# Conditioned pooling, attention and low-rank expert feed-forward layers with residuals

A Trainium2 kernel in raw Bass, and a series of changes to it. Each change is traced through the code, then its result is given.

The kernel handles 8 blocks of 512 tokens, each block being 16 rows of 32 tokens in four 128-partition groups. Every engine has its own program; on PE, Act and DVE it is a prologue for block 0, a step for block 1, a hardware loop over blocks 2 to 6, a step for block 7, and a tail. In one step PE runs attention for block `n`, the first expert layer and `fc1` of the second for block `n - 1`, and `final` of the second for block `n - 2`, using eight PSUM banks that are shared between stages. Act does exponentials, activations and PSUM copies, DVE does softmax statistics, transposes and residual sums, Pool does index work and elementwise passes, and DMAs load tokens and gather per-row expert weights. Explicit semaphores, compared with counts derived from the block number, supply all order between engines and guard the reuse of each bank and buffer.

## The inputs

The reference program's inputs, by name, type and shape:

~~~text
x: float32 [128, 32, 128]
itok_B_0_2: int32 [128]
itok_Sx32_0_1023: int32 [32, 32]
condB_uprev: float32 [128]
itok_B_0_7: int32 [128]
itok_B_0_15: int32 [128]
mask_SxS_bk0: bool [32, 32]
mask_Sx32_bk1: bool [32, 32]
L0_cond_W1: float32 [128, 32]
L0_cond_b1: float32 [32]
L0_cond_v: float32 [32]
L1_cond_Wq: float32 [128, 128]
L1_cond_bq: float32 [128]
L1_cond_Wk: float32 [128, 128]
L1_cond_bk: float32 [128]
L1_cond_Wv: float32 [128, 128]
L1_cond_bv: float32 [128]
L1_cond_Wo: float32 [128, 128]
L1_cond_bo: float32 [128]
L2_cond_wi: float32 [512, 128]
L2_cond_wo: float32 [128, 512]
L2_cond_common_wi_a: float32 [16, 128]
L2_cond_common_wi_b: float32 [512, 16]
L2_cond_common_wo_a: float32 [16, 512]
L2_cond_common_wo_b: float32 [128, 16]
L2_cond_experts_wi_a: float32 [8, 16, 128]
L2_cond_experts_wi_b: float32 [8, 512, 16]
L2_cond_experts_wo_a: float32 [8, 16, 512]
L2_cond_experts_wo_b: float32 [8, 128, 16]
L3_cond_fc1_w: float32 [512, 128]
L3_cond_fc1_b: float32 [512]
L3_cond_fc2_w: float32 [96, 512]
L3_cond_fc2_b: float32 [96]
L3_cond_experts_w: float32 [16, 32, 512]
L3_cond_experts_b: float32 [16, 32]
~~~

## The kernel

This version passes the check below. Parts that the changes do not touch are left out, as marked.

~~~python
from contextlib import ExitStack
import concourse.bass as bass
from concourse import mybir
F32 = mybir.dt.float32
F32R = mybir.dt.float32r
I32 = mybir.dt.int32
U8 = mybir.dt.uint8
ALU = mybir.AluOpType
ACT = mybir.ActivationFunctionType
AX = mybir.AxisListType
P = 128
B = 128
S = 32
D = 128
Q4 = P // S
G = 4
TOK = G * P
NBLK = B * S // TOK
ROWS = G * Q4
TILES = B // Q4
A0 = 32
TH = 3
H = 16
DH = D // H
HG = 4
H4 = H // HG
F = 512
FC = F // P
RANK = 16
E2 = 8
E3 = 16
PART = 32
SHARED = D - PART
SCALE = DH ** -0.5
NEG = -1e30
LAM_MAX, LAM_RATE, ALPHA = 10.0, 5.0, 2.0
# ... lines 37 to 40 left out
R_IA, R_IB, R_OA, R_OB, R_FB, R_END = 0, D, D + F, D + 2 * F, 2 * D + 2 * F, 3 * D + 2 * F
# ... lines 42 to 44 left out
EARLY = W_END + R_END + I_END
DMA_ROWS = [r for r in range(ROWS) if r % Q4 != Q4 - 1]
def cond_resid_kernel(nc, xt, xn, ints, bools, cols, attn_w, rank_w, ffn_w, fc2t, e3t, out):
    with ExitStack() as ctx:
        def sb(name, shape, dt=F32):
            return ctx.enter_context(nc.sbuf_tensor(name, shape, dt))
        def bank(name):
            return ctx.enter_context(nc.psum_tensor(name, [P, 512], F32))
        def sem(name):
            return ctx.enter_context(nc.semaphore(name))
# ... lines 55 to 71 left out
        def parts(name, shape):
            return sb(name + "_h", shape, F32R), sb(name + "_l", shape, F32R)
# ... lines 74 to 117 left out
        oT = sb("oT", [P, G, P])
        x2T = sb("x2T", [D, TOK])
        x2p = parts("x2", [D, TOK])
        lowm = sb("lowm", [P, TOK])
        lowp = parts("lowp", [P, TOK])
        outn = lowm[:, :].rearrange("p (g d) -> p g d", g=G)
        x3T = sb("x3T", [D, TOK])
        x3p = parts("x3", [D, TOK])
        x3bn = sb("x3bn", [P, 2, TOK])
        x3b, x3n = (x3bn[:, k, :] for k in range(2))
        btmp = x3bn[:, :, :].rearrange("p k (t s) -> p (k t) s", s=S)
        hT = sb("hT", [P, FC, TOK])
        hid = sb("hid", [P, FC, TOK])
        rw = sb("rw", [P, ROWS, FC, D])
        o_s = sb("o_s", [P, G, D])
        pA0, pA1, pS0, pS1, pV, pB0, pB1, pB2 = (
            bank(n) for n in ("pA0", "pA1", "pS0", "pS1", "pV", "pB0", "pB1", "pB2"))
        pS = [pS0, pS1]
        GIN = [pB1, pB2, pS0, pS1]
        WOUT = [[pB1, pA0, pB0, pB2], [pB1, pS0, pB0, pB2]]
        ld_cols, ld_ints, ld_bools, ld_scorer, ld_w1 = (
            sem("ld_cols"), sem("ld_ints"), sem("ld_bools"), sem("ld_scorer"), sem("ld_w1"))
        ld_attn, ld_rank, ld_ffn, ld_rw = sem("ld_attn"), sem("ld_rank"), sem("ld_ffn"), sem("ld_rw")
        ld_xT, ld_xN, st_out = sem("ld_xT"), sem("ld_xN"), sem("st_out")
        prep = sem("prep")
        w_high, w_low = sem("w_high"), sem("w_low")
        prep_act, prep_pe, prep_pool = sem("prep_act"), sem("prep_pe"), sem("prep_pool")
        ids_sb = sem("ids_sb")
        tables, vblk_sb, busy_sb = sem("tables"), sem("vblk_sb"), sem("busy_sb")
        h_ps, th_sb, s_ps = sem("h_ps"), sem("th_sb"), sem("s_ps")
        l0_step, l0_exp, spread_sb, pool_ps, x1_sb = (
            sem("l0_step"), sem("l0_exp"), sem("spread_sb"), sem("pool_ps"), sem("x1_sb"))
        q_ps, k_ps, v_ps = sem("q_ps"), sem("k_ps"), sem("v_ps")
        bqk_sb, q_sb, k_sb, v_sb = sem("bqk_sb"), sem("q_sb"), sem("k_sb"), sem("v_sb")
# ... lines 152 to 155 left out
        low_ps, low_sb, lowl_sb = sem("low_ps"), sem("low_sb"), sem("lowl_sb")
        hid_ps, hid_sb, rwo_sb = sem("hid_ps"), sem("hid_sb"), [sem("rwo_sb%d" % g) for g in range(G)]
        aT_ps, aT_sb, bpair_sb, weff_ps, weff_sb = (
            sem("aT_ps"), sem("aT_sb"), sem("bpair_sb"), sem("weff_ps"), sem("weff_sb"))
# ... lines 160 to 165 left out
        def at(eng, s, value):
            if isinstance(value, int) and value <= 0:
                return
            eng.wait_ge(s, value)
        N_FFN, N_RW = 2, 1 + FC
        PREP_VEC = [0]
        def bias_steps(first, last):
            n = last - first
            def by_token(x):
                return x[:, :].unsqueeze(1).to_broadcast([P, n, S])
            def by_tile(x):
                return x[:, first:last].unsqueeze(2).to_broadcast([P, n, S])
# ... lines 178 to 182 left out
        def _(sp):
            def load_xT(i):
                at(sp, x1_sb, i)
                sp.dma_start(xT[:, :], xt[i]).then_inc(ld_xT, 16)
            def load_xN(i):
                at(sp, pool_ps, i)
                sp.dma_start(xN[:, :, :], xn[i]).then_inc(ld_xN, 16)
            def load_x(i):
                load_xT(i)
                load_xN(i)
            def store(i):
                at(sp, res_sb, i + 1)
                sp.dma_start(out[i], o_s[:, :, :]).then_inc(st_out, 16)
# ... lines 196 to 210 left out
            def gather(i):
                for r in DMA_ROWS:
                    if r % Q4 == 0:
                        at(sp, out_ps, G * (i - 1) + r // Q4 + 1)
                    e = sp.value_load(e2i[0:1, bass.ds(ROWS * i + r, 1)], min_val=0, max_val=E2 - 1)
                    sp.dma_start(rwo[:, r, :, :].rearrange("p c d -> p (c d)"),
                                 weff[:, bass.ds(e, 1), :, :].rearrange("p o c d -> p (o c d)")).then_inc(rwo_sb[r // Q4], 16)
# ... lines 218 to 234 left out
        def _(pool):
            ids_made = [0]
            def step(ins):
                ids_made[0] += 1
                ins.then_inc(ids_sb, 1)
                pool.wait_ge(ids_sb, ids_made[0])
            def wrap(col, width, n):
                x, t = intf[:, col:col + width], under[:, 0:width]
                step(pool.tensor_scalar(t, x, 0.0, float(n), ALU.is_lt, ALU.mult))
                step(pool.tensor_tensor(x, x, t, ALU.add))
                step(pool.tensor_scalar(x, x, 0.0, float(n - 1), ALU.max, ALU.min))
# ... lines 246 to 262 left out
            def strength():
                pool.wait_ge(prep_act, 1)
                step(pool.tensor_scalar(lam[:, :], lam[:, :], LAM_MAX, 2.0, ALU.mult, ALU.min))
                step(pool.tensor_scalar(sparse[:, :], lam[:, :], 1.0, None, ALU.is_ge))
                step(pool.tensor_scalar(dense[:, :], lam[:, :], 1.0, None, ALU.is_lt))
                step(pool.tensor_tensor(dense[:, :], dense[:, :], lam[:, :], ALU.mult))
                assert ids_made[0] == IDS_LAM
            def third_layer_ids():
                wrap(I_E3, B, E3)
                step(pool.tensor_scalar(oh3[:, :], intf[0:E3 + 1, I_E3:I_E3 + B], cols_s[0:E3 + 1, C_E3:C_E3 + 1],
                                        None, ALU.is_equal))
                assert ids_made[0] == IDS_OH3
            def second_layer_ids():
                wrap(I_E2, B, E2)
                step(pool.tensor_copy(e2i[:, :], intf[:, I_E2:I_E2 + B]))
            def later_ids():
                step(pool.tensor_scalar(oh2[:, :], intf[:, I_E2:I_E2 + B], cols_s[:, C_E2:C_E2 + 1], ALPHA,
                                        ALU.is_equal, ALU.mult))
                step(pool.tensor_copy(e3i[:, :], intf[:, I_E3:I_E3 + B]))
                assert ids_made[0] == IDS_END
            def values_home():
                pool.memset(vb[:, :, :, :, :], 0.0).then_inc(prep_pool, 1)
                pool.wait_ge(prep_pool, 1)
                for q in range(Q4):
                    pool.memset(vb[S * q:S * q + S, :, :, q, DH:DH + 1], 1.0).then_inc(prep_pool, 1)
                pool.wait_ge(prep_pool, 1 + Q4)
# ... lines 289 to 294 left out
            def subtract_max(i, g):
                at(pool, mx_sb, G * i + g + 1)
                pool.tensor_tensor(sc[:, g % 2, :, :], sc[:, g % 2, :, :],
                                   rmax[:, g % 2, :].unsqueeze(2).to_broadcast([P, H, S]),
                                   ALU.subtract).then_inc(sub_sb, 1)
            def biased_x3(i):
                at(pool, x3l_sb, i + 1)
                at(pool, x3t_ps, i)
                pool.tensor_tensor(x3b[:, :].rearrange("p (r s) -> p r s", s=S),
                                   x3T[:, :].rearrange("p (r s) -> p r s", s=S),
                                   fbias[:, bass.ds(ROWS * i, ROWS)].unsqueeze(2).to_broadcast([P, ROWS, S]),
                                   ALU.add).then_inc(x3b_sb, 1)
            def expert_weights(i, part):
                if isinstance(i, int) and i == NBLK - 1:
# ... lines 309 to 323 left out
            def weight_lows(to, first, width, n):
                at(pool, w_high, n)
                pool.tensor_tensor(ffn_p[1][:, to:to + width], ffn_s[:, first:first + width],
                                   ffn_p[0][:, to:to + width], ALU.subtract).then_inc(w_low, 1)
            halves = cols_s[:, C_HEAD:C_HEAD + H4].rearrange("p (k o) -> p k o", k=2)
            pool.tensor_tensor(emask[:, :], halves[:, :, 0], halves[:, :, 1], ALU.add).then_inc(bpair_sb, 1)
            pool.wait_ge(bpair_sb, 1)
            pool.tensor_tensor(emask[:, :], emask[:, :], emask[:, :], ALU.add).then_inc(bpair_sb, 1)
            subtract_max(0, 0)
            subtract_max(0, 1)
# ... lines 334 to 368 left out
        def _(act):
# ... lines 370 to 372 left out
            act.wait_ge(ld_cols, 16)
            act.activation(lam[:, :], cols_s[:, C_U:C_U + TILES], ACT.Exp, scale=-LAM_RATE).then_inc(prep_act, 1)
            def tanh(i):
                at(act, h_ps, i + 1)
                act.activation(th[:, :], pV[:, 0:P], ACT.Tanh, bias=scorer_s[:, 0:1]).then_inc(th_sb, 1)
            def l0_exps(i):
                at(act, l0_step, L0_STEPS * i + 3)
                act.activation(l0e[:, :, :], l0s[:, :, :], ACT.Exp).then_inc(l0_exp, 1)
            def spread_weights(i):
                at(act, l0_step, L0_STEPS * (i + 1))
                at(act, pool_ps, i)
                for q in range(Q4):
                    k = slice(S * q, S * q + S)
                    act.activation(poolP[k, :, k], poolT[k, :, :], ACT.Copy).then_inc(spread_sb, 1)
            def queries(i):
                at(act, q_ps, i + 1)
                at(act, sc_ps, HG * i)
                act.activation(qT[:, :], pA1[:, :], ACT.Identity, bias=bqk[:, 0:1]).then_inc(q_sb, 1)
            def values(i):
                at(act, v_ps, i + 1)
                for q in range(Q4):
                    part = slice(S * q, S * q + S)
                    act.activation(vb[part, :, :, q, 0:DH].rearrange("p g h d -> p (g h) d"),
                                   pV[part, :].rearrange("p (n d) -> p n d", d=DH), ACT.Copy).then_inc(v_sb, 1)
            def exps(i, g):
                t = G * i + g
                at(act, sub_sb, t + 1)
                at(act, pt_sb, t - 1)
                act.activation(ex[:, g % 2, :, :], sc[:, g % 2, :, :], ACT.Exp).then_inc(ex_sb, 1)
            def relu(i, c):
                at(act, hid_ps, FC * i + c + 1)
                act.activation(hid[:, c, :], [pB1, pB2, pB0, pB1][c][:, :], ACT.Relu).then_inc(hid_sb, 1)
            def gelu(i, c):
                at(act, g_ps, FC * i + c + 1)
                act.activation(hT[:, c, :], GIN[c][:, :], ACT.Gelu,
                               bias=cols_s[:, C_FC1B + c:C_FC1B + c + 1]).then_inc(g_sb, 1)
            def out_rows(i):
                at(act, out_ps, G * (i + 1))
                act.activation(outn[:, :, :].rearrange("p g d -> p (g d)"), pB2[:, :], ACT.Copy).then_inc(outn_sb, 1)
            def out_factor():
                act.wait_ge(aT_ps, 1)
                act.activation(aT[:, :], pA1[:, :], ACT.Copy).then_inc(aT_sb, 1)
            def expert_out(half, j):
                act.wait_ge(weff_ps, Q4 * half + j + 1)
                act.activation(weff[:, 2 * j:2 * j + 2, 2 * half:2 * half + 2, :].rearrange("p k c d -> p c k d"),
                               WOUT[half][j][:, :].rearrange("p (c k d) -> p c k d", c=2, k=2),
                               ACT.Copy).then_inc(weff_sb, 1)
            def x2_high(i):
                at(act, x2_sb, i + 1)
                act.activation(x2p[0][:, :], x2T[:, :], ACT.Copy).then_inc(x2h_sb, 1)
            def table(n, function):
                at(act, tables, 2 * n - (2 if function is ACT.Exp else 1))
                act.activation(spare[:, :], cols_s[:, C_IOTA:C_IOTA + 1], function).then_inc(tables, 1)
            def weight_highs(to, first, width):
                act.activation(ffn_p[0][:, to:to + width], ffn_s[:, first:first + width], ACT.Copy).then_inc(w_high, 1)
            def token_major(i, ps=pB0):
                at(act, x3t_ps, i + 1)
                act.activation(x3n[:, :], ps[:, :], ACT.Copy).then_inc(x3n_sb, 1)
            def next_x():
                act.wait_ge(x1_sb, 1)
                act.dma_start(xT[:, :], xt[1]).then_inc(ld_xT, 16)
                act.wait_ge(pool_ps, 1)
                act.dma_start(xN[:, :, :], xn[1]).then_inc(ld_xN, 16)
            for hg in range(HG):
                k = slice(S * hg, S * hg + S)
                act.activation(bqk[k, :], cols_s[k, C_BQ:C_BK + HG].rearrange("p (b a) -> p a b", b=2)[:, hg, :],
                               ACT.Copy).then_inc(bqk_sb, 1)
            act.wait_ge(ld_scorer, 32)
            tanh(0)
            l0_exps(0)
            act.wait_ge(busy_sb, 2)
            spread_weights(0)
            act.wait_ge(prep, P_COUNT)
            act.activation(ltab[:, :], ctab[:, :], ACT.Ln).then_inc(prep_act, 1)
            next_x()
            act.wait_ge(bqk_sb, HG)
            queries(0)
            act.activation(spare[:, :], cols_s[:, C_IOTA:C_IOTA + 1], ACT.Exp).then_inc(prep_act, 1)
            act.wait_ge(prep_act, 3)
            act.wait_ge(prep_pool, 1 + Q4)
            values(0)
            act.wait_ge(ld_ffn, 16 * N_FFN)
            weight_highs(N_EIA, W_EIA, P + F)
            exps(0, 0)
            weight_highs(N_FC1, W_FC1, F)
            exps(0, 1)
            out_factor()
# ... lines 460 to 474 left out
            x2_high(0)
            def step_of(n, last, next_block=True):
                queries(n)
                table(n, ACT.Exp)
# ... lines 479 to 504 left out
            for c in range(FC):
                relu(NBLK - 1, c)
            out_rows(NBLK - 1)
            token_major(NBLK - 2, pA1)
            for c in range(FC):
                gelu(NBLK - 1, c)
# ... lines 511 to 513 left out
        def _(pe):
            mm = pe.matmul
            def keep_busy(n, ps, w):
                for _ in range(n):
                    mm(ps[:, :], w[:, 0:P], w[:, 0:TOK], start=True, stop=True)
            def scorer_in(i):
                at(pe, ld_xT, 16 * (i + 1))
                at(pe, x2_sb, i - 1)
                rows = xT[:, :].rearrange("p (g q s) -> p g q s", g=G, q=Q4)
                for q in range(Q4):
                    last = mm(pV[S * q:S * q + S, 0:P], w1_s[:, 0:A0], rows[:, :, q, :], start=True, stop=True)
                last.then_inc(h_ps, 1)
            def scorer_out(i):
                at(pe, th_sb, i + 1)
                at(pe, q_sb, i)
                mm(pA1[:, 0:P], vblk[:, :], th[:, :], start=True, stop=True).then_inc(s_ps, 1)
            def pooling(i):
                at(pe, ld_xN, 16 * (i + 1))
                at(pe, spread_sb, Q4 * (i + 1))
                at(pe, k_sb, i)
                for g in range(G):
                    last = mm(pA0[:, P * g:P * g + P], xN[:, g, :], poolP[:, g, :], start=True, stop=True)
                last.then_inc(pool_ps, 1)
            def project(i, ps, w, done):
                at(pe, x1_sb, i + 1)
                mm(ps[:, :], w[:, :], x1T[:, :], start=True, stop=True).then_inc(done, 1)
            def queries(i):
                project(i, pA1, wq_s, q_ps)
            def keys(i):
                project(i, pA0, wk_s, k_ps)
            def values(i):
                at(pe, th_sb, (1 if i == 0 else min(i + 2, NBLK)) if isinstance(i, int) else i + 2)
                for g in range(G):
                    last = mm(pV[:, P * g:P * g + P], x1T[:, P * g:P * g + P], wv_s[:, :], start=True, stop=True)
                last.then_inc(v_ps, 1)
            def by_head(ps):
                return ps[:, :].rearrange("p (h g t) -> p h g t", h=H4, g=G)
# ... lines 551 to 567 left out
            def weigh(i, hg):
                at(pe, pt_sb, HG * i + hg + 1)
                if hg == 0:
                    at(pe, v_sb, Q4 * (i + 1))
                if hg == 2:
                    at(pe, on_sb, HG * i + 2)
                w = Q4 * (DH + 1)
                for g in range(G):
                    for h4 in range(H4):
                        at_col = (hg % 2) * G * w + g * w
                        last = mm(pV[S * h4:S * h4 + S, at_col:at_col + w], pt[:, hg % 2, G * h4 + g, :],
                                  vb[:, g, H4 * hg + h4, :, :], start=True, stop=True)
                last.then_inc(pv_ps, 1)
            def attn_out(i):
                at(pe, o_sb, i + 1)
                mm(pV[:, :], wo_s[:, :], oT[:, :, :], start=True, stop=True).then_inc(wo_ps, 1)
            def parts3(ps, w, x, start, stop, low=None):
                mm(ps, w[0], x[0], start=start, stop=False)
                mm(ps, w[1], x[0], start=False, stop=False)
                if low is not None:
                    at(pe, *low)
                return mm(ps, w[0], x[1], start=False, stop=stop)
            def weight(first, c=0):
                return [w[:, first + P * c:first + P * c + P] for w in ffn_p]
            def chunk(pair, c):
                return [w[:, c, :] for w in pair]
            def whole(pair):
                return [w[:, :] for w in pair]
            HID = [pB1, pB2, pB0, pB1]
            def low(i):
                at(pe, x2h_sb, i + 1)
                at(pe, x3_sb, 2 * i - 1)
                parts3(pB0[:, :], weight(N_EIA), whole(x2p), True, True, (x2l_sb, i + 1)).then_inc(low_ps, 1)
            def hidden(i, c):
                if c == 1:
                    at(pe, res_sb, i - 1 if isinstance(i, int) and i == NBLK - 1 else i)
                if c == 2:
                    at(pe, x3n_sb, i - 1 if isinstance(i, int) and i == NBLK - 1 else i)
                if c == 3:
                    at(pe, hid_sb, FC * i + 1)
                parts3(HID[c][:, :], weight(N_I, c), whole(x2p), True, False)
            def hidden_expert(i, c):
                at(pe, low_sb, 2 * (i + 1))
                parts3(HID[c][:, :], weight(N_EIB, c), whole(lowp), False, True, (lowl_sb, i + 1)).then_inc(hid_ps, 1)
            def out_rows(i):
                at(pe, hid_sb, FC * (i + 1))
                for g in range(G):
                    at(pe, rwo_sb[g], 16 * len(DMA_ROWS) // G * (i + 1))
                    at(pe, rwp_sb, G * i + g + 1)
                    for c in range(FC):
                        for q in range(Q4):
                            tok = slice(P * g + S * q, P * g + S * q + S)
                            last = mm(pB2[S * q:S * q + S, P * g:P * g + P], hid[:, c, tok],
                                      rwo[:, Q4 * g + q, c, :], start=(c == 0), stop=(c == FC - 1))
                    last.then_inc(out_ps, 1)
            def out_turn(i):
                at(pe, outn_sb, i + 1)
                for g in range(G):
                    last = pe.transpose(pB0[:, P * g:P * g + P], outn[:, g, :], ident[:, :])
                last.then_inc(outT_ps, 1)
            def out_factor():
                pe.wait_ge(ld_ffn, 16 * N_FFN)
                pe.wait_ge(q_sb, 1)
                for c in range(FC):
                    last = pe.transpose(pA1[:, P * c:P * c + P], ffn_s[:, W_EOA + P * c:W_EOA + P * c + P],
                                        ident[:, :])
                last.then_inc(aT_ps, 1)
            def base_out(half, j):
                if half == 0 and j == 0:
                    pe.wait_ge(prep, P_WO)
                if half == 0 and j == 1:
                    pe.wait_ge(k_sb, 1)
                if half == 0 and j == 2:
                    pe.wait_ge(prep, P_PRODUCTS)
                if half == 0 and j == 3:
# ... lines 643 to 664 left out
            def fc1(i):
# ... lines 666 to 673 left out
                for c in range(FC - 1):
                    mm(GIN[c][:, :], weight(N_FC1, c)[0], x3p[1][:, :], start=False, stop=True).then_inc(g_ps, 1)
                parts3(GIN[FC - 1][:, :], weight(N_FC1, FC - 1), whole(x3p), True, True).then_inc(g_ps, 1)
            def token_major(i, ps=pB0):
                at(pe, x3b_sb, i + 1)
                if not (isinstance(i, int) and i >= NBLK - 2):
                    at(pe, low_sb, 2 * (i + 2) - 1)
                for g in range(G):
                    last = pe.transpose(ps[:, P * g:P * g + P], x3b[:, P * g:P * g + P], ident[:, :])
                last.then_inc(x3t_ps, 1)
            def final(i, g, ps=pB2):
                if g == 0:
                    at(pe, rw_sb, ROWS * (i + 1))
                    at(pe, g_sb, FC * (i + 1))
                for c in range(FC):
                    for q in range(Q4):
                        tok = slice(P * g + S * q, P * g + S * q + S)
                        last = mm(ps[S * q:S * q + S, P * g:P * g + P], hT[:, c, tok],
                                  rw[:, Q4 * g + q, c, :], start=(c == 0), stop=(c == FC - 1))
                if ps is not pB2:
                    last.then_inc(row_ps, 1)
                elif g == G - 1:
                    last.then_inc(fin_ps, 1)
            LAST = [pV, pA1, pA0, pB1]
# ... lines 698 to 710 left out
            def factor(first, width):
                return rank_s[0:RANK, first:first + width]
            def prepare_wi():
                mm(pB0[:, :], factor(R_IA, D), factor(R_IB, F), start=True, stop=True).then_inc(prep_pe, 1)
            def prepare_wo():
                for c in range(FC):
                    last = mm(pB1[:, P * c:P * c + P], factor(R_OA + P * c, P), factor(R_OB, D), start=True, stop=True)
                last.then_inc(prep_pe, 1)
                mm(pB2[:, 0:1], wo_s[:, :], cols_s[:, C_BV:C_BV + 1], start=True, stop=True).then_inc(prep_pe, 1)
            def prepare_last_bias():
                pe.wait_ge(ids_sb, IDS_OH3)
                mm(pB2[:, P:P + B], rank_s[:, R_FB:R_END], oh3[:, :], start=True, stop=True).then_inc(prep_pe, 1)
            pe.wait_ge(busy_sb, 1)
            keep_busy(9, pS0, x2p[0])
            pe.wait_ge(ld_w1, 16)
            pe.sem_inc(fin_ps, 1)
            scorer_in(0)
            keep_busy(2, pS0, x2p[0])
            pe.wait_ge(vblk_sb, 1 + Q4)
            scorer_out(0)
            keep_busy(14, pS0, x2p[0])
            pooling(0)
            keep_busy(2, pS0, x2p[0])
            pe.wait_ge(ld_attn, 16)
            keys(0)
            queries(0)
            values(0)
            pe.wait_ge(ld_rank, 16)
            pe.wait_ge(ld_cols, 16)
            prepare_wo()
            keep_busy(3, pS0, x2p[0])
            scores(0, 0)
            keep_busy(3, pA0, x2p[0])
            prepare_wi()
            prepare_last_bias()
            keep_busy(4, pA0, x2p[0])
            scores(0, 1)
            keep_busy(3, pA0, x2p[0])
            base_out(0, 0)
            out_factor()
# ... lines 751 to 774 left out
            def step_of(n, last, next_block=True):
# ... lines 776 to 792 left out
                if next_block:
                    scorer_out(n + 1)
                if last is not None:
                    final(last, 2)
                scores(n, 0)
                if last is not None:
                    final(last, 3)
                values(n)
                if last is not None:
                    hidden(n - 1, 0)
                    hidden_expert(n - 1, 0)
                scores(n, 1)
                hidden(n - 1, 1)
                hidden_expert(n - 1, 1)
                weigh(n, 0)
                hidden(n - 1, 2)
                hidden_expert(n - 1, 2)
                weigh(n, 1)
                hidden(n - 1, 3)
                hidden_expert(n - 1, 3)
                weigh(n, 2)
                out_rows(n - 1)
                weigh(n, 3)
                if next_block:
                    pooling(n + 1)
                out_turn(n - 1)
                attn_out(n)
                fc1(n - 1)
            step_of(1, None)
            with pe.Fori(2, NBLK - 1) as n:
                step_of(n, n - 2)
            step_of(NBLK - 1, NBLK - 3, False)
            low(NBLK - 1)
            final(NBLK - 2, 0, pA0)
            final(NBLK - 2, 1, pA0)
            for c in range(FC):
                hidden(NBLK - 1, c)
                hidden_expert(NBLK - 1, c)
            final(NBLK - 2, 2, pA0)
            out_rows(NBLK - 1)
            final(NBLK - 2, 3, pA0)
            out_turn(NBLK - 1)
            token_major(NBLK - 2, pA1)
            keep_busy(2, pS0, ffn_p[0])
            fc1(NBLK - 1)
            token_major(NBLK - 1, pB0)
            final_by_chunk(NBLK - 1)
        @block.vector
        def _(dve):
            tt, ts, stt = dve.tensor_tensor, dve.tensor_scalar, dve.scalar_tensor_tensor
            def step(ins):
                PREP_VEC[0] += 1
                ins.then_inc(prep, 1)
                dve.wait_ge(prep, PREP_VEC[0])
            def prepare_pooling():
                dve.wait_ge(ld_ints, 16)
                step(dve.tensor_copy(intf[:, :], ints_s[:, :]))
                assert PREP_VEC[0] == P_INTS
                step(ts(cnt[:, :], intf[:, I_TYPE:I_TYPE + TILES], 0.0, None, ALU.is_equal))
                step(stt(neg_c[:, :], intf[:, I_TYPE:I_TYPE + TILES], 1.0, cnt[:, :], ALU.is_equal, ALU.subtract))
                dve.wait_ge(ld_cols, 16)
                mask_tokens(0, TILES)
                count_tokens(0, G)
            def mask_tokens(first, last):
                n = last - first
                step(tt(masked[:, first:last, :], cols_s[:, C_SIGN:C_SIGN + S].unsqueeze(1).to_broadcast([P, n, S]),
                        neg_c[:, first:last].unsqueeze(2).to_broadcast([P, n, S]), ALU.is_equal))
            def count_tokens(first, last):
                c = cnt[:, first:last]
                step(dve.tensor_reduce(c, masked[:, first:last, :], AX.X, ALU.add))
                step(ts(c, c, -1.0, float(S), ALU.mult, ALU.add))
            def prepare_hits():
                dve.wait_ge(ids_sb, IDS_IDX)
                step(tt(hits[:, :, :], idxm[:, :].unsqueeze(1).to_broadcast([P, S, S]),
                        cols_s[:, C_IOTA:C_IOTA + S].unsqueeze(2).to_broadcast([P, S, S]), ALU.is_equal))
            def prepare_counts():
                step(dve.tensor_reduce(ntab[:, :], hits[:, :, :], AX.X, ALU.add))
                step(ts(ctab[:, :], ntab[:, :], 1.0, None, ALU.max))
                assert PREP_VEC[0] == P_COUNT
                step(ts(ztab[:, :], ntab[:, :], -0.5, -2 * NEG, ALU.add, ALU.mult))
                step(ts(ntab[:, :], mk[:, 0:S], -1.0, None, ALU.add))
            def prepare_bias():
                dve.wait_ge(prep_act, 2)
                dve.wait_ge(ids_sb, IDS_LAM)
                step(tt(ltab[:, :], ltab[:, :], ztab[:, :], ALU.min))
                for args in bias_steps(0, G):
                    step(tt(*args))
            def later_bias(first, last):
                for args in bias_steps(first, last):
                    step(tt(*args))
            def prepare_product(first, ps, n):
                dve.wait_ge(prep_pe, n)
                dve.wait_ge(ld_ffn, 16 * N_FFN)
                w = ffn_s[:, first:first + F]
                step(stt(w, ps[:, :], ALPHA, w, ALU.mult, ALU.add))
            def prepare_biases():
                dve.wait_ge(prep_pe, 4)
                step(tt(bo_eff[:, :], pB2[:, 0:1], cols_s[:, C_BO:C_BO + 1], ALU.add))
                step(dve.tensor_copy(fbias[:, :], pB2[:, P:P + B]))
                assert PREP_VEC[0] == P_FBIAS
            def pool_weights(i, part):
                n = L0_STEPS * i
                if part == 0:
                    at(dve, s_ps, i + 1)
                    stt(l0s[:, :, :], masked[:, bass.ds(G * i, G), :], NEG,
                        pA1[:, 0:P].rearrange("p (g l) -> p g l", g=G), ALU.mult, ALU.add).then_inc(l0_step, 1)
                    at(dve, l0_step, n + 1)
                    dve.tensor_reduce(l0m[:, :], l0s[:, :, :], AX.X, ALU.max).then_inc(l0_step, 1)
                    at(dve, l0_step, n + 2)
                    tt(l0s[:, :, :], l0s[:, :, :], l0m[:, :].unsqueeze(2).to_broadcast([P, G, S]),
                       ALU.subtract).then_inc(l0_step, 1)
                    return
                at(dve, l0_exp, i + 1)
                dve.tensor_reduce(l0d[:, :], l0e[:, :, :], AX.X, ALU.add).then_inc(l0_step, 1)
                at(dve, l0_step, n + 4)
                tt(l0r[:, :], l0d[:, :], cnt[:, bass.ds(G * i, G)], ALU.mult).then_inc(l0_step, 1)
                at(dve, l0_step, n + 5)
                dve.reciprocal(l0c[:, :], l0r[:, :]).then_inc(l0_step, 1)
                at(dve, l0_step, n + 6)
                tt(l0e[:, :, :], l0e[:, :, :], l0c[:, :].unsqueeze(2).to_broadcast([P, G, S]),
                   ALU.mult).then_inc(l0_step, 1)
                at(dve, l0_step, n + 7)
                at(dve, spread_sb, Q4 * i)
                dve.transpose(poolT[:, :, :], l0e[:, :, :]).then_inc(l0_step, 1)
            def x1(i):
                at(dve, pool_ps, i + 1)
                at(dve, x2_sb, i)
                tt(x1T[:, :], pA0[:, :], xT[:, :], ALU.add).then_inc(x1_sb, 1)
            def keys(i):
                at(dve, k_ps, i + 1)
                stt(kb[:, :, :], pA0[:, :].unsqueeze(1).to_broadcast([P, H4, TOK]), bqk[:, 1:2],
                    cols_s[:, C_HEAD:C_HEAD + H4].unsqueeze(2).to_broadcast([P, H4, TOK]),
                    ALU.add, ALU.mult).then_inc(k_sb, 1)
            def score_max(i, g):
                t = G * i + g
                at(dve, sc_ps, t + 1)
                at(dve, ex_sb, t - 1)
                stt(sc[:, g % 2, :, :].rearrange("p (h g) t -> p h (g t)", h=H4),
                    pS[g % 2][:, :].rearrange("p (h t) -> p h t", h=H4), SCALE,
                    bias[:, bass.ds(G * i, G), :].rearrange("p (o g) t -> p o (g t)", o=1).to_broadcast([P, H4, P]),
                    ALU.mult, ALU.add).then_inc(sc_sb, 1)
                at(dve, sc_sb, t + 1)
                dve.tensor_reduce(rmax[:, g % 2, :], sc[:, g % 2, :, :], AX.X, ALU.max).then_inc(mx_sb, 1)
            def turn(i, g):
                t = G * i + g
                at(dve, ex_sb, t + 1)
                at(dve, pv_ps, t - 1)
                dve.transpose(pt[:, g % 2, :, :], ex[:, g % 2, :, :]).then_inc(pt_sb, 1)
            def normalise(i, pair):
                n = G // 2 * i + pair
                at(dve, pv_ps, 2 * n + 2)
                sums = pV[:, 0:2 * H * (DH + 1)].rearrange("p (n d) -> p n d", d=DH + 1)
                dve.reciprocal(rc[:, :, :, :].rearrange("p u g q -> p (u g q)"), sums[:, :, DH]).then_inc(rc_sb, 1)
                at(dve, rc_sb, n + 1)
                for u in range(2):
                    tt(on[:, :, :, 2 * pair + u, :],
                       sums[:, H * u:H * u + H, 0:DH].rearrange("p (g q) d -> p g q d", q=Q4),
                       rc[:, u, :, :].unsqueeze(3).to_broadcast([P, G, Q4, DH]), ALU.mult).then_inc(on_sb, 1)
                if pair == 0:
                    return
                at(dve, on_sb, 2 * n + 2)
                dve.transpose(oT[:, :, :], on[:, :, :, :, :].rearrange("p g q a d -> p g (q a d)")).then_inc(o_sb, 1)
            def x2(i):
                at(dve, wo_ps, i + 1)
                stt(x2T[:, :], pV[:, :], bo_eff[:, 0:1], x1T[:, :], ALU.add, ALU.add).then_inc(x2_sb, 1)
            def x2_low(i):
                at(dve, x2h_sb, i + 1)
                tt(x2p[1][:, :], x2T[:, :], x2p[0][:, :], ALU.subtract).then_inc(x2l_sb, 1)
            def rows_of(x, i):
                return x[:, bass.ds(ROWS * i, ROWS)].unsqueeze(2).to_broadcast([P, ROWS, S])
            def by_row(x):
                return x[:, :].rearrange("p (r s) -> p r s", s=S)
            def mask_low(i):
                at(dve, low_ps, i + 1)
                tt(by_row(lowm), by_row(pB0), rows_of(oh2, i), ALU.mult).then_inc(low_sb, 1)
                at(dve, low_sb, 2 * i + 1)
                dve.tensor_copy(lowp[0][:, :], lowm[:, :]).then_inc(low_sb, 1)
                at(dve, low_sb, 2 * i + 2)
                tt(lowp[1][:, :], lowm[:, :], lowp[0][:, :], ALU.subtract).then_inc(lowl_sb, 1)
            def x3(i):
                at(dve, outT_ps, i + 1)
                tt(x3T[:, :], pB0[:, :], x2T[:, :], ALU.add).then_inc(x3_sb, 1)
                at(dve, x3_sb, 2 * i + 1)
                dve.tensor_copy(x3p[0][:, :], x3T[:, :]).then_inc(x3_sb, 1)
                at(dve, x3_sb, 2 * i + 2)
                tt(x3p[1][:, :], x3T[:, :], x3p[0][:, :], ALU.subtract).then_inc(x3l_sb, 1)
            def result(i):
                at(dve, fin_ps, i + 2)
                at(dve, x3n_sb, i + 1)
                at(dve, st_out, 16 * (i + 1))
                tt(o_s[:, :, :].rearrange("p g d -> p (g d)"), pB2[:, :], x3n[:, :], ALU.add).then_inc(res_sb, 1)
            dve.memset(x2p[0][:, :].bitcast(F32), 1.0).then_inc(busy_sb, 1)
            dve.memset(poolP[:, :, :], 0.0).then_inc(busy_sb, 1)
            dve.wait_ge(busy_sb, 2)
            def result_from(i, ps):
                at(dve, x3n_sb, i + 1)
                at(dve, st_out, 16 * (i + 1))
                tt(o_s[:, :, :].rearrange("p g d -> p (g d)"), ps[:, :], x3n[:, :], ALU.add).then_inc(res_sb, 1)
            def result_of_group(g):
                at(dve, end_ps, g + 1)
                if g == 0:
                    at(dve, x3n_sb, NBLK)
                    at(dve, st_out, 16 * NBLK)
                tt(o_s[:, g, :], [pV, pA1, pA0, pB1][g][:, 0:P], x3n[:, P * g:P * g + P], ALU.add).then_inc(end_sb, 1)
            prepare_pooling()
            pool_weights(0, 0)
            pool_weights(0, 1)
            x1(0)
            prepare_hits()
            prepare_counts()
            dve.wait_ge(bqk_sb, HG)
            keys(0)
            prepare_bias()
            score_max(0, 0)
            score_max(0, 1)
            prepare_product(W_O, pB1, 1)
            assert PREP_VEC[0] == P_WO
            turn(0, 0)
            score_max(0, 2)
            prepare_product(W_I, pB0, 3)
            assert PREP_VEC[0] == P_PRODUCTS
            prepare_biases()
            turn(0, 1)
            score_max(0, 3)
            count_tokens(G, TILES)
            pool_weights(1, 0)
            turn(0, 2)
            normalise(0, 0)
            pool_weights(1, 1)
            turn(0, 3)
            normalise(0, 1)
            later_bias(G, 2 * G)
            x2(0)
            x1(1)
            x2_low(0)
            def step_of(n, last, next_block=True):
                if last is not None:
                    x2_low(n - 1)
                if last is None:
                    dve.wait_ge(ids_sb, IDS_END)
                mask_low(n - 1)
                keys(n)
                if next_block:
                    pool_weights(n + 1, 0)
                score_max(n, 0)
                score_max(n, 1)
                if last is not None:
                    result(last)
                turn(n, 0)
                score_max(n, 2)
                turn(n, 1)
                score_max(n, 3)
                turn(n, 2)
                normalise(n, 0)
                if next_block:
                    pool_weights(n + 1, 1)
                if last is None:
                    later_bias(2 * G, TILES)
                turn(n, 3)
                normalise(n, 1)
                x3(n - 1)
                x2(n)
                if next_block:
                    x1(n + 1)
            step_of(1, None)
            with dve.Fori(2, NBLK - 1) as n:
                step_of(n, n - 2)
            step_of(NBLK - 1, NBLK - 3, False)
            x2_low(NBLK - 1)
            mask_low(NBLK - 1)
            x3(NBLK - 1)
            dve.wait_ge(row_ps, G)
            result_from(NBLK - 2, pA0)
            for g in range(G):
                result_of_group(g)
IDS_IDX = 7
IDS_LAM = 11
IDS_OH3 = 15
IDS_END = 21
P_INTS = 1
P_COUNT = 9
P_WO = 16
P_PRODUCTS = 17
P_FBIAS = 19
L0_STEPS = 8
def kernel(**inputs):
# ... lines 1079 to 1082 left out
    def ca(x):
        return np.ascontiguousarray(x)
    def quads(x):
        return np.tile(x, (Q4, 1))
    def by_tile(x):
        return np.repeat(x.reshape(TILES, Q4).T, S, axis=0)
# ... lines 1089 to 1110 left out
    cols[0:TH * A0, C_B1] = np.tile(a["L0_cond_b1"], TH)
    cols[0:TH * A0, C_V:C_V + P] = np.tile(a["L0_cond_v"][:, None], (TH, P))
    cols[:, C_IDENT:C_END] = np.eye(P)
    attn_w = np.concatenate([np.tile(a["L0_cond_W1"], (1, TH)), a["L1_cond_Wq"].T, a["L1_cond_Wk"].T,
# ... lines 1115 to 1139 left out
    for name in arrays:
        arrays[name] = ca(arrays[name])
        args[name] = nc.dram_tensor(name + "_dram", arrays[name].shape, mybir.dt.from_np(arrays[name].dtype),
                                    kind="ExternalInput").ap()
    out = nc.dram_tensor("out_dram", (NBLK, P, G, D), F32, kind="ExternalOutput").ap()
# ... lines 1145 to 1149 left out
~~~

## The check

Each version is built for the chip and then run in the instruction-level simulator with its race detector on. The run must end, and the outputs must be finite and agree with the reference within bounds. A version can fail by a data race (a PSUM bank conflict among them), a semaphore race, a deadlock, NaN or inf, wrong values, a read of memory that it has not written, or a refusal by the build. The simulator fills memory that was never written with NaN and refuses most reads of bytes that still belong to an earlier tile.

## Change 1, to the kernel above

~~~diff
--- before.py
+++ after.py
@@ -130,8 +130,9 @@
         hid = sb("hid", [P, FC, TOK])
         rw = sb("rw", [P, ROWS, FC, D])
         o_s = sb("o_s", [P, G, D])
-        pA0, pA1, pS0, pS1, pV, pB0, pB1, pB2 = (
-            bank(n) for n in ("pA0", "pA1", "pS0", "pS1", "pV", "pB0", "pB1", "pB2"))
+        pooled = ctx.enter_context(nc.psum_tensor("pooled", [P, Q4, 512], F32))
+        pA0, pA1, pS0, pS1 = (pooled[:, q, :] for q in range(Q4))
+        pV, pB0, pB1, pB2 = (bank(n) for n in ("pV", "pB0", "pB1", "pB2"))
         pS = [pS0, pS1]
         GIN = [pB1, pB2, pS0, pS1]
         WOUT = [[pB1, pA0, pB0, pB2], [pB1, pS0, pB0, pB2]]
@@ -441,7 +442,6 @@
             tanh(0)
             l0_exps(0)
             act.wait_ge(busy_sb, 2)
-            spread_weights(0)
             act.wait_ge(prep, P_COUNT)
             act.activation(ltab[:, :], ctab[:, :], ACT.Ln).then_inc(prep_act, 1)
             next_x()
@@ -527,9 +527,17 @@
                 at(pe, th_sb, i + 1)
                 at(pe, q_sb, i)
                 mm(pA1[:, 0:P], vblk[:, :], th[:, :], start=True, stop=True).then_inc(s_ps, 1)
+            def first_pooling():
+                pe.wait_ge(ld_xN, 16)
+                pe.wait_ge(l0_step, L0_STEPS)
+                for g in range(G):
+                    for q in range(Q4):
+                        k = slice(S * q, S * q + S)
+                        last = mm(pooled[:, q, S * g:S * g + S], xN[k, g, :], poolT[k, g, :], start=True, stop=True)
+                last.then_inc(pool_ps, 1)
             def pooling(i):
                 at(pe, ld_xN, 16 * (i + 1))
-                at(pe, spread_sb, Q4 * (i + 1))
+                at(pe, spread_sb, Q4 * i)
                 at(pe, k_sb, i)
                 for g in range(G):
                     last = mm(pA0[:, P * g:P * g + P], xN[:, g, :], poolP[:, g, :], start=True, stop=True)
@@ -609,12 +617,13 @@
             def hidden_expert(i, c):
                 at(pe, low_sb, 2 * (i + 1))
                 parts3(HID[c][:, :], weight(N_EIB, c), whole(lowp), False, True, (lowl_sb, i + 1)).then_inc(hid_ps, 1)
-            def out_rows(i):
-                at(pe, hid_sb, FC * (i + 1))
-                for g in range(G):
+            def out_rows(i, *groups):
+                for g in groups:
                     at(pe, rwo_sb[g], 16 * len(DMA_ROWS) // G * (i + 1))
                     at(pe, rwp_sb, G * i + g + 1)
                     for c in range(FC):
+                        if g == 0 and c in (0, FC - 1):
+                            at(pe, hid_sb, FC * i + max(c, FC - 2) + 1)
                         for q in range(Q4):
                             tok = slice(P * g + S * q, P * g + S * q + S)
                             last = mm(pB2[S * q:S * q + S, P * g:P * g + P], hid[:, c, tok],
@@ -728,9 +737,9 @@
             keep_busy(2, pS0, x2p[0])
             pe.wait_ge(vblk_sb, 1 + Q4)
             scorer_out(0)
-            keep_busy(14, pS0, x2p[0])
-            pooling(0)
-            keep_busy(2, pS0, x2p[0])
+            keep_busy(12, pS0, x2p[0])
+            first_pooling()
+            keep_busy(2, pV, x2p[0])
             pe.wait_ge(ld_attn, 16)
             keys(0)
             queries(0)
@@ -810,9 +819,11 @@
                 weigh(n, 1)
                 hidden(n - 1, 3)
                 hidden_expert(n - 1, 3)
+                out_rows(n - 1, 0)
                 weigh(n, 2)
-                out_rows(n - 1)
+                out_rows(n - 1, 1, 2)
                 weigh(n, 3)
+                out_rows(n - 1, 3)
                 if next_block:
                     pooling(n + 1)
                 out_turn(n - 1)
@@ -829,7 +840,7 @@
                 hidden(NBLK - 1, c)
                 hidden_expert(NBLK - 1, c)
             final(NBLK - 2, 2, pA0)
-            out_rows(NBLK - 1)
+            out_rows(NBLK - 1, *range(G))
             final(NBLK - 2, 3, pA0)
             out_turn(NBLK - 1)
             token_major(NBLK - 2, pA1)
@@ -912,12 +923,17 @@
                 tt(l0e[:, :, :], l0e[:, :, :], l0c[:, :].unsqueeze(2).to_broadcast([P, G, S]),
                    ALU.mult).then_inc(l0_step, 1)
                 at(dve, l0_step, n + 7)
-                at(dve, spread_sb, Q4 * i)
+                at(dve, spread_sb, Q4 * (i - 1))
                 dve.transpose(poolT[:, :, :], l0e[:, :, :]).then_inc(l0_step, 1)
             def x1(i):
                 at(dve, pool_ps, i + 1)
                 at(dve, x2_sb, i)
                 tt(x1T[:, :], pA0[:, :], xT[:, :], ALU.add).then_inc(x1_sb, 1)
+            def first_x1():
+                dve.wait_ge(pool_ps, 1)
+                by_slot = lambda x: x[:, :].rearrange("p (g q s) -> p q g s", g=G, q=Q4)
+                tt(by_slot(x1T), pooled[:, :, 0:P].rearrange("p q (g s) -> p q g s", g=G), by_slot(xT),
+                   ALU.add).then_inc(x1_sb, 1)
             def keys(i):
                 at(dve, k_ps, i + 1)
                 stt(kb[:, :, :], pA0[:, :].unsqueeze(1).to_broadcast([P, H4, TOK]), bqk[:, 1:2],
@@ -997,8 +1013,8 @@
             prepare_pooling()
             pool_weights(0, 0)
             pool_weights(0, 1)
-            x1(0)
             prepare_hits()
+            first_x1()
             prepare_counts()
             dve.wait_ge(bqk_sb, HG)
             keys(0)
@@ -1014,7 +1030,7 @@
             prepare_biases()
             turn(0, 1)
             score_max(0, 3)
-            count_tokens(G, TILES)
+            count_tokens(G, 2 * G)
             pool_weights(1, 0)
             turn(0, 2)
             normalise(0, 0)
@@ -1048,6 +1064,7 @@
                     pool_weights(n + 1, 1)
                 if last is None:
                     later_bias(2 * G, TILES)
+                    count_tokens(2 * G, TILES)
                 turn(n, 3)
                 normalise(n, 1)
                 x3(n - 1)
~~~

The change pools block 0 from `poolT` into four banks of `pooled`, splits `out_rows` by groups, and divides `count_tokens` between two places. Two things are to be checked: whether the columns of `cnt` that `pool_weights(2, 1)` reads hold final counts by then, and whether the shifted `spread_sb` thresholds in `pooling` and `pool_weights` each stand for the intended block's spread.

`prepare_pooling` fills all 32 columns of `cnt` with `ALU.is_equal` against 0.0, so each holds 0 or 1 until `count_tokens` replaces it. Columns 0 to 3 are counted there, 4 to 7 by `count_tokens(G, 2 * G)`, and 8 to 31 in `step_of(1, None)`, below `later_bias(2 * G, TILES)`.

In that step `pool_weights(n + 1, 1)` is `pool_weights(2, 1)`, and it stands above that call in DVE's program. It multiplies `l0d` by `cnt[:, bass.ds(G * i, G)]`, columns 8 to 11, which are still flags. Where the tile's type is not 0 the flag is 0, `l0r` becomes 0, and `dve.reciprocal` writes infinity into `l0c`, which the following `tt` reads.

Without `spread_weights(0)`, block 1 makes the first four increments of `spread_sb`. `Q4 * i` in `pooling` therefore counts blocks 1 to `i`, and `Q4 * (i - 1)` in `pool_weights` counts every earlier spread. Block 0's `poolT` is read by `first_pooling`, and `first_x1` waits for `pool_ps` before block 1's transpose. Those thresholds hold; `l0c` is not finite.

Verdict: it produces NaN or inf.

Result: the version produced NaN or inf.

~~~text
NonfiniteError: l0c has 8192 nonfinite elements, 50%
~~~

## Change 2, to the kernel above

This one passes the check and is taken as given; some later changes start from it.

~~~diff
--- before.py
+++ after.py
@@ -130,8 +130,9 @@
         hid = sb("hid", [P, FC, TOK])
         rw = sb("rw", [P, ROWS, FC, D])
         o_s = sb("o_s", [P, G, D])
-        pA0, pA1, pS0, pS1, pV, pB0, pB1, pB2 = (
-            bank(n) for n in ("pA0", "pA1", "pS0", "pS1", "pV", "pB0", "pB1", "pB2"))
+        pooled = ctx.enter_context(nc.psum_tensor("pooled", [P, Q4, 512], F32))
+        pA0, pA1, pS0, pS1 = (pooled[:, q, :] for q in range(Q4))
+        pV, pB0, pB1, pB2 = (bank(n) for n in ("pV", "pB0", "pB1", "pB2"))
         pS = [pS0, pS1]
         GIN = [pB1, pB2, pS0, pS1]
         WOUT = [[pB1, pA0, pB0, pB2], [pB1, pS0, pB0, pB2]]
@@ -441,7 +442,6 @@
             tanh(0)
             l0_exps(0)
             act.wait_ge(busy_sb, 2)
-            spread_weights(0)
             act.wait_ge(prep, P_COUNT)
             act.activation(ltab[:, :], ctab[:, :], ACT.Ln).then_inc(prep_act, 1)
             next_x()
@@ -527,9 +527,17 @@
                 at(pe, th_sb, i + 1)
                 at(pe, q_sb, i)
                 mm(pA1[:, 0:P], vblk[:, :], th[:, :], start=True, stop=True).then_inc(s_ps, 1)
+            def first_pooling():
+                pe.wait_ge(ld_xN, 16)
+                pe.wait_ge(l0_step, L0_STEPS)
+                for g in range(G):
+                    for q in range(Q4):
+                        k = slice(S * q, S * q + S)
+                        last = mm(pooled[:, q, S * g:S * g + S], xN[k, g, :], poolT[k, g, :], start=True, stop=True)
+                last.then_inc(pool_ps, 1)
             def pooling(i):
                 at(pe, ld_xN, 16 * (i + 1))
-                at(pe, spread_sb, Q4 * (i + 1))
+                at(pe, spread_sb, Q4 * i)
                 at(pe, k_sb, i)
                 for g in range(G):
                     last = mm(pA0[:, P * g:P * g + P], xN[:, g, :], poolP[:, g, :], start=True, stop=True)
@@ -609,12 +617,13 @@
             def hidden_expert(i, c):
                 at(pe, low_sb, 2 * (i + 1))
                 parts3(HID[c][:, :], weight(N_EIB, c), whole(lowp), False, True, (lowl_sb, i + 1)).then_inc(hid_ps, 1)
-            def out_rows(i):
-                at(pe, hid_sb, FC * (i + 1))
-                for g in range(G):
+            def out_rows(i, *groups):
+                for g in groups:
                     at(pe, rwo_sb[g], 16 * len(DMA_ROWS) // G * (i + 1))
                     at(pe, rwp_sb, G * i + g + 1)
                     for c in range(FC):
+                        if g == 0 and c in (0, FC - 1):
+                            at(pe, hid_sb, FC * i + max(c, FC - 2) + 1)
                         for q in range(Q4):
                             tok = slice(P * g + S * q, P * g + S * q + S)
                             last = mm(pB2[S * q:S * q + S, P * g:P * g + P], hid[:, c, tok],
@@ -728,9 +737,9 @@
             keep_busy(2, pS0, x2p[0])
             pe.wait_ge(vblk_sb, 1 + Q4)
             scorer_out(0)
-            keep_busy(14, pS0, x2p[0])
-            pooling(0)
-            keep_busy(2, pS0, x2p[0])
+            keep_busy(12, pS0, x2p[0])
+            first_pooling()
+            keep_busy(2, pV, x2p[0])
             pe.wait_ge(ld_attn, 16)
             keys(0)
             queries(0)
@@ -810,9 +819,11 @@
                 weigh(n, 1)
                 hidden(n - 1, 3)
                 hidden_expert(n - 1, 3)
+                out_rows(n - 1, 0)
                 weigh(n, 2)
-                out_rows(n - 1)
+                out_rows(n - 1, 1, 2)
                 weigh(n, 3)
+                out_rows(n - 1, 3)
                 if next_block:
                     pooling(n + 1)
                 out_turn(n - 1)
@@ -829,7 +840,7 @@
                 hidden(NBLK - 1, c)
                 hidden_expert(NBLK - 1, c)
             final(NBLK - 2, 2, pA0)
-            out_rows(NBLK - 1)
+            out_rows(NBLK - 1, *range(G))
             final(NBLK - 2, 3, pA0)
             out_turn(NBLK - 1)
             token_major(NBLK - 2, pA1)
@@ -912,12 +923,17 @@
                 tt(l0e[:, :, :], l0e[:, :, :], l0c[:, :].unsqueeze(2).to_broadcast([P, G, S]),
                    ALU.mult).then_inc(l0_step, 1)
                 at(dve, l0_step, n + 7)
-                at(dve, spread_sb, Q4 * i)
+                at(dve, spread_sb, Q4 * (i - 1))
                 dve.transpose(poolT[:, :, :], l0e[:, :, :]).then_inc(l0_step, 1)
             def x1(i):
                 at(dve, pool_ps, i + 1)
                 at(dve, x2_sb, i)
                 tt(x1T[:, :], pA0[:, :], xT[:, :], ALU.add).then_inc(x1_sb, 1)
+            def first_x1():
+                dve.wait_ge(pool_ps, 1)
+                by_slot = lambda x: x[:, :].rearrange("p (g q s) -> p q g s", g=G, q=Q4)
+                tt(by_slot(x1T), pooled[:, :, 0:P].rearrange("p q (g s) -> p q g s", g=G), by_slot(xT),
+                   ALU.add).then_inc(x1_sb, 1)
             def keys(i):
                 at(dve, k_ps, i + 1)
                 stt(kb[:, :, :], pA0[:, :].unsqueeze(1).to_broadcast([P, H4, TOK]), bqk[:, 1:2],
@@ -997,8 +1013,8 @@
             prepare_pooling()
             pool_weights(0, 0)
             pool_weights(0, 1)
-            x1(0)
             prepare_hits()
+            first_x1()
             prepare_counts()
             dve.wait_ge(bqk_sb, HG)
             keys(0)
@@ -1014,7 +1030,7 @@
             prepare_biases()
             turn(0, 1)
             score_max(0, 3)
-            count_tokens(G, TILES)
+            count_tokens(G, 2 * G)
             pool_weights(1, 0)
             turn(0, 2)
             normalise(0, 0)
@@ -1044,10 +1060,13 @@
                 score_max(n, 3)
                 turn(n, 2)
                 normalise(n, 0)
+                if last is None:
+                    count_tokens(2 * G, TILES)
                 if next_block:
                     pool_weights(n + 1, 1)
                 if last is None:
                     later_bias(2 * G, TILES)
+                    count_tokens(2 * G, TILES)
                 turn(n, 3)
                 normalise(n, 1)
                 x3(n - 1)
~~~

## Change 3, to the kernel above

~~~diff
--- before.py
+++ after.py
@@ -609,12 +609,13 @@
             def hidden_expert(i, c):
                 at(pe, low_sb, 2 * (i + 1))
                 parts3(HID[c][:, :], weight(N_EIB, c), whole(lowp), False, True, (lowl_sb, i + 1)).then_inc(hid_ps, 1)
-            def out_rows(i):
-                at(pe, hid_sb, FC * (i + 1))
-                for g in range(G):
+            def out_rows(i, *groups):
+                for g in groups:
                     at(pe, rwo_sb[g], 16 * len(DMA_ROWS) // G * (i + 1))
                     at(pe, rwp_sb, G * i + g + 1)
                     for c in range(FC):
+                        if g == 0 and c in (0, FC - 1):
+                            at(pe, hid_sb, FC * i + max(c, FC - 2) + 1)
                         for q in range(Q4):
                             tok = slice(P * g + S * q, P * g + S * q + S)
                             last = mm(pB2[S * q:S * q + S, P * g:P * g + P], hid[:, c, tok],
@@ -810,9 +811,11 @@
                 weigh(n, 1)
                 hidden(n - 1, 3)
                 hidden_expert(n - 1, 3)
+                out_rows(n - 1, 0)
                 weigh(n, 2)
-                out_rows(n - 1)
+                out_rows(n - 1, 1, 2)
                 weigh(n, 3)
+                out_rows(n - 1, 3)
                 if next_block:
                     pooling(n + 1)
                 out_turn(n - 1)
@@ -829,7 +832,7 @@
                 hidden(NBLK - 1, c)
                 hidden_expert(NBLK - 1, c)
             final(NBLK - 2, 2, pA0)
-            out_rows(NBLK - 1)
+            out_rows(NBLK - 1, *range(G))
             final(NBLK - 2, 3, pA0)
             out_turn(NBLK - 1)
             token_major(NBLK - 2, pA1)
~~~

The change splits `out_rows` into calls on chosen groups, with group 0 waiting on `hid_sb` before its first and its last chunk. Two things are to be checked: whether the first of these waits covers every `relu` read of `pB2` before the bank is rewritten, and whether the second covers the last chunk of `hid` for all groups.

`relu(i, 1)` is the only `relu` that reads `pB2`, and it brings `hid_sb` to `FC * i + 2`. At `c = 0` group 0 waits for `FC * i + max(c, FC - 2) + 1`, which is `FC * i + 3`. Act's queue is a strict FIFO and each `relu` adds one on completion, so the reads of `pB1`, `pB2` and `pB0` by the first three are finished before the bank is rewritten. `relu(i, 3)` reads `pB1`, which `out_rows` does not touch.

At `c = 3` the wait is for `FC * i + 4`, so chunk 3 of `hid` is complete; chunks 0 to 2 were covered at `c = 0`. Groups 1 to 3 are issued on PE behind both waits and need no count of their own.

`relu(n - 1, 3)` waits for `hid_ps` from `hidden_expert(n - 1, 3)`, which PE issues before `out_rows(n - 1, 0)`. Between the parts, `weigh(n, 2)` and `weigh(n, 3)` write only `pV`. The parts add 1, 2 and 1 to `out_ps`, and the tail passes `*range(G)`, so each block still adds four.

Verdict: it passes the check.

Result: the version passed the check.

## Change 4, on top of change 2

~~~diff
--- before.py
+++ after.py
@@ -1013,8 +1013,8 @@
             prepare_pooling()
             pool_weights(0, 0)
             pool_weights(0, 1)
+            x1(0)
             prepare_hits()
-            first_x1()
             prepare_counts()
             dve.wait_ge(bqk_sb, HG)
             keys(0)
@@ -1066,7 +1066,6 @@
                     pool_weights(n + 1, 1)
                 if last is None:
                     later_bias(2 * G, TILES)
-                    count_tokens(2 * G, TILES)
                 turn(n, 3)
                 normalise(n, 1)
                 x3(n - 1)
~~~

The change replaces `first_x1()` by `x1(0)`, placed before `prepare_hits()`, and drops the later of the two `count_tokens(2 * G, TILES)` calls. Two things are to be checked: whether `cnt` from column `2 * G` on is final before `pool_weights(2, 1)` reads it, and whether all the columns of `pA0` that `x1(0)` reads hold the pooled sums of block 0 in token order.

Three `count_tokens` calls remain: columns 0 to 3 in `prepare_pooling`, 4 to 7 before `pool_weights(1, 0)`, and 8 to 31 in `step_of(1, None)` directly after `normalise(n, 0)`. The last stands above `pool_weights(n + 1, 1)`, which is `pool_weights(2, 1)` there, and both of its steps wait on `prep`. Columns 8 to 11 are final when they are read, so the dropped call was a repetition.

`x1(0)` waits for `pool_ps` and adds `pA0[:, :]` to `xT`. `pA0` is `pooled[:, 0, :]`, 512 columns. `first_pooling` writes `pooled[:, q, S * g:S * g + S]`, so in bank `q = 0` it fills columns 0 to 127 only. PE's writes before it go to `pS0`, to `pV` and, in `scorer_out(0)`, to `pA1`; `keys(0)` writes `pA0` only after `x1_sb`, which `x1(0)` itself increments.

Columns 128 to 511 of `pA0` have no writer when `x1(0)` reads them. The filled columns are also out of token order: they hold slot 0 of four groups, and slots 1 to 3 lie in the other banks. The read touches memory that was never written.

Verdict: it reads memory that it has not written, or goes out of bounds.

Result: the version read memory that it had not written, or went out of bounds.

~~~text
RuntimeError: Attempt to read data for psum tensor pooled (id: 1) accessed memory that's partially uninitialized
~~~

## Change 5, on top of change 2

~~~diff
--- before.py
+++ after.py
@@ -1030,7 +1030,7 @@
             prepare_biases()
             turn(0, 1)
             score_max(0, 3)
-            count_tokens(G, 2 * G)
+            count_tokens(G, TILES)
             pool_weights(1, 0)
             turn(0, 2)
             normalise(0, 0)
@@ -1060,13 +1060,10 @@
                 score_max(n, 3)
                 turn(n, 2)
                 normalise(n, 0)
-                if last is None:
-                    count_tokens(2 * G, TILES)
                 if next_block:
                     pool_weights(n + 1, 1)
                 if last is None:
                     later_bias(2 * G, TILES)
-                    count_tokens(2 * G, TILES)
                 turn(n, 3)
                 normalise(n, 1)
                 x3(n - 1)
~~~

The change counts all columns of `cnt` from `G` to `TILES` in one `count_tokens` call before `pool_weights(1, 0)` and removes both later calls. Two things are to be checked: whether every column of `cnt` is final before the `pool_weights` call that reads it, and whether the waits and assertions on `prep` still match the position of each `step`.

`prepare_pooling` counts columns 0 to 3 of `cnt`, which `pool_weights(0, 1)` reads. `count_tokens(G, TILES)` counts columns 4 to 31 ahead of `pool_weights(1, 0)`. `pool_weights(i, 1)` reads columns `G * i` to `G * i + 3`: 4 to 7 for block 1 and, with `NBLK` = 8, 28 to 31 for block 7. All those reads come later in DVE's program, and both steps of the call wait on `prep` before DVE continues. `masked` covers all 32 tiles from `mask_tokens(0, TILES)`, so one call gives every column its final count.

`step` increments `PREP_VEC`, adds one to `prep` and waits for that same number, so DVE's own waits follow any placement. The asserted values are 1, 9, 16, 17 and 19, and the last, `P_FBIAS`, is checked in `prepare_biases`, before this call. The call has two steps whatever its width, so it takes `prep` from 19 to 21. The four steps removed from `step_of(1, None)` come after all assertions. The printed waits of other engines, `P_COUNT`, `P_WO` and `P_PRODUCTS`, are at most 17 and keep their meaning.

Verdict: it passes the check.

Result: the version passed the check.

## Change 6, to the kernel above

~~~diff
--- before.py
+++ after.py
@@ -130,8 +130,9 @@
         hid = sb("hid", [P, FC, TOK])
         rw = sb("rw", [P, ROWS, FC, D])
         o_s = sb("o_s", [P, G, D])
-        pA0, pA1, pS0, pS1, pV, pB0, pB1, pB2 = (
-            bank(n) for n in ("pA0", "pA1", "pS0", "pS1", "pV", "pB0", "pB1", "pB2"))
+        pooled = ctx.enter_context(nc.psum_tensor("pooled", [P, Q4, 512], F32))
+        pA0, pA1, pS0, pS1 = (pooled[:, q, :] for q in range(Q4))
+        pV, pB0, pB1, pB2 = (bank(n) for n in ("pV", "pB0", "pB1", "pB2"))
         pS = [pS0, pS1]
         GIN = [pB1, pB2, pS0, pS1]
         WOUT = [[pB1, pA0, pB0, pB2], [pB1, pS0, pB0, pB2]]
~~~

The change allocates `pA0`, `pA1`, `pS0` and `pS1` as slices of one four-bank tensor `pooled` and leaves the other four banks as separate tensors. Two things are to be checked: whether each slice `pooled[:, q, :]` covers exactly one PSUM bank with all eight banks kept distinct, and whether every later indexing and `rearrange` of these names addresses the same elements as before.

`pooled` has shape `[P, Q4, 512]` in `F32`: 8 KiB in each partition. The Trainium skill's PSUM page gives 16 KiB per partition in eight banks of 2 KiB. `pooled` and the four tensors of 2 KiB fill this exactly, so no gap is left and each starts at a multiple of 2 KiB. `pooled[:, q, :]` is 512 four-byte elements, one whole bank, and the four values of `q` give four different banks. The eight names still stand for eight banks, so each wait that guards a bank guards the same set of accesses.

Each name is now a two-dimensional view with 128 partitions and 512 columns of step 1. `pA0[:, P * g:P * g + P]`, `pA1[:, 0:P]` and `pS[g % 2][:, :].rearrange("p (h t) -> p h t", h=H4)` index partition and column only, so they reach the same elements within the bank. The kernel uses such views already: `x3b` and `x3n` are `x3bn[:, k, :]` and are sliced the same way. `GIN`, `WOUT` and `pS` are built after the names are bound. Each matmul output stays inside one slice, hence in one bank.

Verdict: it passes the check.

Result: the version passed the check.

## Change 7, on top of change 2

~~~diff
--- before.py
+++ after.py
@@ -737,9 +737,9 @@
             keep_busy(2, pS0, x2p[0])
             pe.wait_ge(vblk_sb, 1 + Q4)
             scorer_out(0)
-            keep_busy(12, pS0, x2p[0])
-            first_pooling()
-            keep_busy(2, pV, x2p[0])
+            keep_busy(14, pS0, x2p[0])
+            pooling(0)
+            keep_busy(2, pS0, x2p[0])
             pe.wait_ge(ld_attn, 16)
             keys(0)
             queries(0)
@@ -819,11 +819,9 @@
                 weigh(n, 1)
                 hidden(n - 1, 3)
                 hidden_expert(n - 1, 3)
-                out_rows(n - 1, 0)
                 weigh(n, 2)
-                out_rows(n - 1, 1, 2)
+                out_rows(n - 1)
                 weigh(n, 3)
-                out_rows(n - 1, 3)
                 if next_block:
                     pooling(n + 1)
                 out_turn(n - 1)
@@ -1066,7 +1064,6 @@
                     pool_weights(n + 1, 1)
                 if last is None:
                     later_bias(2 * G, TILES)
-                    count_tokens(2 * G, TILES)
                 turn(n, 3)
                 normalise(n, 1)
                 x3(n - 1)
~~~

The change returns block 0 to `pooling(0)`, calls `out_rows(n - 1)` once per step without group arguments, and drops the later `count_tokens` call. Two things are to be checked: whether `pooling(0)` puts block 0's pooled sums into every column of `pooled` that `first_x1` reads, and whether each `out_rows(n - 1)` call issues all `G` groups with their `out_ps` increments.

`pooling(0)` waits for `ld_xN`; its thresholds on `spread_sb` and `k_sb` are 0, for which `at` returns at once. Its matmuls read `poolP`. Act's prologue holds no `spread_weights(0)`, so the only earlier writer is `dve.memset(poolP[:, :, :], 0.0)`, DVE's second increment of `busy_sb`. PE has waited for `busy_sb` >= 1, which the memset of `x2p[0]` supplies. `scorer_out(0)` waits for `th_sb`, but Act waits for `busy_sb` 2 only after `tanh(0)`. Nothing orders the read of `poolP` after its memset.

The matmuls also fill only `pA0`, while `first_x1` reads columns 0 to 127 of all four banks, and no weights of block 0 are in `poolP`. That fault follows, since `first_x1` waits for `pool_ps` from this same call.

`out_rows(n - 1)` passes no groups, so its loop body never runs and `out_ps` gets nothing; only the tail's call adds 4. Act's `out_rows(NBLK - 1)` waits for 32, which is never reached. This lies in the block steps and the tail, so the race on `poolP` in the prologue comes first.

Verdict: it fails with a data race.

Result: the version failed with a data race.

~~~text
RaceCondition: Single-core race (core 0)
READ(poolP) without proper synchronization with prior op WRITE(poolP) which is DVE instruction #2, but this READ is only synchronized with DVE instructions through #1.
Prior Instruction I-3925 : DVE Memset out=[dt.float32@poolP_set:[[512, 128], [1, 512]]] mode=Const constant=0  update:S[busy_sb]++1
Current Instruction I-2538 :  PE Matmult wait:S[ld_xN]>=16 out=[dt.float32@pooled_set:[[2048, 128], [1, 128]]] in=[dt.float32@poolP_set:[[512, 128], [1, 128]], dt.float32@xN_set:[[512, 128], [1, 128]]] start_tensor_calc=True stop_tensor_calc=True tile_size=(128, 128) tile_position=(0, 0) 
~~~
